# A change to a kernel

A Trainium2 kernel in Tile. Each change is traced through the code before it is run; then its result is given, and at the end why.

## The inputs

The reference program's inputs, by name, type and shape:

~~~text
L0_attn_x: float32 [1, 2048, 256]
L0_attn_W_qkv: float32 [256, 768]
L0_attn_W_o: float32 [256, 256]
L0_ffn_w_gate_up: float32 [2048, 256]
L0_ffn_w_proj: float32 [256, 1024]
L1_attn_Wq: float32 [256, 256]
L1_attn_bq: float32 [256]
L1_attn_Wk: float32 [256, 256]
L1_attn_bk: float32 [256]
L1_attn_Wv: float32 [256, 256]
L1_attn_bv: float32 [256]
L1_attn_Wo: float32 [256, 256]
L1_attn_bo: float32 [256]
L1_ffn_w_gate: float32 [256, 1024]
L1_ffn_w_up: float32 [256, 1024]
L1_ffn_w_down: float32 [1024, 256]
~~~

## The kernel

This version passes the check below. Parts that the changes do not touch are left out, as marked.

~~~python
from collections import deque
from contextlib import ExitStack
import ml_dtypes
import numpy as np
import concourse.bass as bass
import concourse.tile as tile
from concourse import mybir
from concourse._compat import with_exitstack
from concourse.masks import make_identity
F32 = mybir.dt.float32
BF16 = mybir.dt.bfloat16
AF = mybir.ActivationFunctionType
ALU = mybir.AluOpType
AX = mybir.AxisListType
PSUM = bass.MemoryType.PSUM
P = 128
S = 2048
E = 256
DC = E // P
H = 16
D = E // H
SLOT = 32
G = 4
F = 1024
FC = F // P
CH = 512
NCH = S // CH
T = CH // P
ORDER = (1, 2, 3, 0)
HALF = 64
MASK = -1.0e30
RB = D
RM = D + 1
@with_exitstack
def macaron_kernel(ctx: ExitStack, tc: tile.TileContext, a, out):
    nc = tc.nc
    cpool = ctx.enter_context(tc.tile_pool(name="const", bufs=1))
    wpool = ctx.enter_context(tc.tile_pool(name="weights", bufs=1))
    xpool = ctx.enter_context(tc.tile_pool(name="x", bufs=1))
    ps2 = ctx.enter_context(tc.tile_pool(name="ps2", bufs=2, space=PSUM))
    ps3 = ctx.enter_context(tc.tile_pool(name="ps3", bufs=3, space=PSUM))
    ps1 = ctx.enter_context(tc.tile_pool(name="ps1", bufs=1, space=PSUM))
    def ps_pair(name):
        return ps2.tile([P, 2, CH], F32, tag="pair", name=name)
    def ps_one(name):
        return ps3.tile([P, CH], F32, tag="one", name=name)
    def ps_acc(name):
        return ps1.tile([P, CH], F32, tag="acc", name=name)
# ... lines 49 to 58 left out
    xs = [xpool.tile([P, DC, CH], F32, tag=f"x{c}", name=f"x{c}") for c in range(NCH)]
    xns = [xpool.tile([P, DC, CH], F32, tag=f"xn{c}", name=f"xn{c}") for c in range(NCH)]
    def load_x(c, engine):
        engine.dma_start(
            out=xs[c], in_=a["xT"][:, c * CH : (c + 1) * CH].rearrange("(dc p) s -> p dc s", p=P)
        )
    ident = cpool.tile([P, P], F32, name="ident")
    make_identity(nc, ident)
    mask_w = cpool.tile([P, CH], BF16, name="mask_w")
# ... lines 68 to 72 left out
    half_m = cpool.tile([P, P], BF16, name="half_m")
# ... lines 74 to 76 left out
    mean_m = cpool.tile([P, P], F32, name="mean_m")
    nc.vector.memset(mean_m, 1.0 / E)
    ones_m = cpool.tile([P, P], F32, name="ones_m")
    nc.vector.memset(ones_m, 1.0)
    eps_ln = cpool.tile([P, 1], F32, name="eps_ln")
    nc.vector.memset(eps_ln, 1e-5)
    eps_rms = cpool.tile([P, 1], F32, name="eps_rms")
    nc.vector.memset(eps_rms, 4 * float(np.finfo(np.float32).eps))
    lpool = ctx.enter_context(tc.tile_pool(name="ln", bufs=1))
    ffn0_scope = ExitStack()
    w0pool = ffn0_scope.enter_context(tc.tile_pool(name="weights0", bufs=1, side="right"))
    wgu0 = w0pool.tile([P, DC, 2 * F], F32, name="wgu0")
    wp0 = w0pool.tile([P, FC, E], F32, name="wp0")
    slope4 = w0pool.tile([P, H], F32, name="slope4")
    base4 = w0pool.tile([P, NCH, H], F32, name="base4")
    alibi = w0pool.tile([P, H, T * NCH], F32, name="alibi")
    jcol = w0pool.tile([P, S // P], F32, name="jcol")
    block_of = w0pool.tile([P, P], BF16, name="block_of")
    later_block = w0pool.tile([P, P], BF16, name="later_block")
    raw_scope = ExitStack()
    rp = raw_scope.enter_context(tc.tile_pool(name="quant_raw", bufs=6))
    qp = raw_scope.enter_context(tc.tile_pool(name="quant", bufs=3))
    def quantize(i):
        if i < 4 * DC:
            n, dc = (0, 2, 1, 3)[i // DC], i % DC
            raw = rp.tile([P, 512], F32, tag="raw", name=f"raw{i}")
            nc.sync.dma_start(
                out=raw, in_=a["w_gu0"][dc * P : (dc + 1) * P, n * 512 : (n + 1) * 512]
            )
            dst = wgu0[:, dc, n * 512 : (n + 1) * 512]
        else:
            n = i - 4 * DC
            raw = rp.tile([P, 2, E], F32, tag="raw", name=f"raw{i}")
            nc.sync.dma_start(
                out=raw,
                in_=a["w_p0"][n * 2 * P : (n + 1) * 2 * P, :].rearrange("(fc p) d -> p fc d", p=P),
            )
            raw = raw.rearrange("p f d -> p (f d)")
            dst = wp0[:, 2 * n : 2 * n + 2, :].rearrange("p f d -> p (f d)")
        wb = qp.tile([P, 512], BF16, tag="wb", name=f"wb{i}")
        nc.vector.tensor_copy(wb, raw)
        aw = qp.tile([P, 512], BF16, tag="aw", name=f"aw{i}")
        nc.scalar.activation(aw, wb, AF.Abs)
        sg = qp.tile([P, 512], BF16, tag="sg", name=f"sg{i}")
        nc.scalar.activation(sg, wb, AF.Sign)
        yield
        ps = ps_one(f"psq{i}")
        nc.tensor.matmul(ps, lhsT=half_m, rhs=aw, start=True, stop=True)
        yield
        sc = qp.tile([P, 512], BF16, tag="sc", name=f"sc{i}")
        nc.vector.tensor_scalar(sc, ps, 1.0 / 64.0, 1e-8, ALU.mult, ALU.max)
        big = qp.tile([P, 512], BF16, tag="big", name=f"big{i}")
        nc.vector.scalar_tensor_tensor(big, sc, 257.0 / 512.0, aw, ALU.mult, ALU.is_lt)
        q = qp.tile([P, 512], BF16, tag="q", name=f"q{i}")
        nc.vector.tensor_tensor(q, big, sg, ALU.mult)
        wh = qp.tile([P, 512], BF16, tag="wh", name=f"wh{i}")
        nc.vector.tensor_tensor(wh, q, sc, ALU.mult)
        df = qp.tile([P, 512], BF16, tag="df", name=f"df{i}")
        nc.vector.tensor_tensor(df, wh, wb, ALU.subtract)
        wq = qp.tile([P, 512], BF16, tag="wq", name=f"wq{i}")
        nc.gpsimd.tensor_tensor(wq, wb, df, ALU.add)
        nc.scalar.copy(dst, wq)
        yield
    def load_attn(layer):
        wqkv = wpool.tile([P, DC, 3 * E], F32, tag="wqkv", name=f"wqkv{layer}")
        nc.sync.dma_start(out=wqkv, in_=a[f"w_qkv{layer}"].rearrange("(dc p) f -> p dc f", p=P))
        wo = wpool.tile([P, G // 2, E], F32, tag="wo", name=f"wo{layer}")
        nc.sync.dma_start(out=wo, in_=a[f"w_o{layer}"].rearrange("(q p) d -> p q d", p=P))
        return wqkv, wo
    background = deque()
    held = deque()
    pending = [0] * NCH
    def draw(work):
        while work and next(work[0], "end") == "end":
            work.popleft()
    def pull():
        draw(background)
    def ready(c):
        while pending[c]:
            pull()
    def root(ps, eps, scale, name):
        tt = lpool.tile([P, CH // SLOT, SLOT], F32, tag="tt", name=f"tt_{name}")
        nc.vector.transpose(tt.rearrange("p b s -> p (b s)"), ps)
        r = lpool.tile([P, CH // SLOT], F32, tag="r", bufs=2, name=f"r_{name}")
        nc.scalar.activation(r, tt[:, :, 0], AF.Sqrt, bias=eps, scale=scale)
        return r
    def spread(r, name):
        nc.vector.reciprocal(r, r)
        sd = lpool.tile([P, CH], F32, tag="sd", bufs=2, name=f"sd_{name}")
        nc.vector.transpose(
            sd.rearrange("p (b s) -> p b s", s=SLOT),
            r.unsqueeze(2).to_broadcast([P, CH // SLOT, SLOT]),
        )
        return sd
    def layernorm(c, name):
        pending[c] += 1
        def pieces():
            x, xn = xs[c], xns[c]
            s = lpool.tile([P, CH], F32, tag="s", bufs=2, name=f"s_{name}")
            nc.gpsimd.tensor_tensor(s, x[:, 0, :], x[:, 1, :], ALU.add)
            yield
            pm = ps_one(f"pm_{name}")
            nc.tensor.matmul(pm, lhsT=mean_m, rhs=s, start=True, stop=True)
            xc = lpool.tile([P, DC, CH], F32, tag="xc", name=f"xc_{name}")
            nc.vector.tensor_tensor(
                xc, x, pm.unsqueeze(1).to_broadcast([P, DC, CH]), ALU.subtract
            )
            nc.scalar.activation(xn, xc, AF.Square)
            v = lpool.tile([P, CH], F32, tag="s", bufs=2, name=f"v_{name}")
            nc.gpsimd.tensor_tensor(v, xn[:, 0, :], xn[:, 1, :], ALU.add)
            yield
            pv = ps_one(f"pv_{name}")
            nc.tensor.matmul(pv, lhsT=mean_m, rhs=v, start=True, stop=True)
            r = root(pv, eps_ln, 1.0, f"ln_{name}")
            yield
            sd = spread(r, f"ln_{name}")
            for dc in range(DC):
                nc.gpsimd.tensor_tensor(xn[:, dc, :], xc[:, dc, :], sd, ALU.mult)
            pending[c] -= 1
            yield
        return pieces()
    def gate_up(xn, wgu, f, name):
        pg = ps_pair(f"pg_{name}")
        for half in range(2):
            for dc in range(DC):
                nc.tensor.matmul(
                    pg[:, half, :],
                    lhsT=wgu[:, dc, half * F + f * P : half * F + (f + 1) * P],
                    rhs=xn[:, dc, :],
                    start=dc == 0,
                    stop=dc == DC - 1,
                )
        return pg
    def down(po, h, w, dc, fs):
        for f in fs:
            nc.tensor.matmul(
                po,
                lhsT=w[:, f, dc * P : (dc + 1) * P],
                rhs=h[:, f, :],
                start=f == 0,
                stop=f == FC - 1,
            )
    def member(xn, wgu, f, to, hp, name):
        pg = gate_up(xn, wgu, f, f"{name}_{f}")
        sl = hp.tile([P, CH], F32, tag="sl", bufs=2, name=f"sl_{name}_{f}")
        nc.scalar.activation(sl, pg[:, 0, :], AF.Silu)
        nc.vector.tensor_tensor(to, sl, pg[:, 1, :], ALU.mult)
    def steps0(c, h, hp, name):
        ss = hp.tile([P, CH], F32, tag="ss", bufs=2, name=f"ss_{name}")
        for f in range(FC):
            member(xns[c], wgu0, f, h[:, f, :], hp, name)
            if f == 0:
                nc.gpsimd.tensor_tensor(ss, h[:, f, :], h[:, f, :], ALU.mult)
            else:
                sq = hp.tile([P, CH], F32, tag="sq", bufs=2, name=f"sq_{name}_{f}")
                nc.scalar.activation(sq, h[:, f, :], AF.Square)
                nc.gpsimd.tensor_tensor(ss, ss, sq, ALU.add)
            yield
        return ss
    def tail0(c, h, ss, hp, name):
        pss = ps_one(f"pss_{name}")
        nc.tensor.matmul(pss, lhsT=ones_m, rhs=ss, start=True, stop=True)
        r = root(pss, eps_rms, 4.0 / F, f"rms_{name}")
        yield
        inv = spread(r, f"rms_{name}")
        yield
        for dc in range(DC):
            po = ps_one(f"po_{name}_{dc}")
            down(po, h, wp0, dc, range(FC))
            y = hp.tile([P, CH], F32, tag="y", bufs=2, name=f"y_{name}_{dc}")
            nc.vector.tensor_tensor(y, po, inv, ALU.mult)
            nc.gpsimd.tensor_tensor(xs[c][:, dc, :], y, xs[c][:, dc, :], ALU.add)
            yield
    def steps1(c, h, hp, name, sparse):
        for q in range(FC // 4):
            hr = hp.tile([P, 4, CH], F32, tag="hr", bufs=2, name=f"hr_{name}_{q}")
            for r in range(4):
                member(xns[c], w1[0], 4 * q + r, hr[:, r, :], hp, name)
                if r == 3:
                    sparse.append(sparsify(h[:, 4 * q : 4 * q + 4, :], hr, hp, f"{name}_{q}"))
                yield
    def sparsify(h, hr, hp, name):
        ab = hp.tile([P, 4, CH], F32, tag="ab", bufs=1, name=f"ab_{name}")
        nc.scalar.activation(ab, hr, AF.Abs)
        ge = hp.tile([P, 6, CH], BF16, tag="ge", bufs=2, name=f"ge_{name}")
        at = 0
        for m in range(3):
            n = 3 - m
            nc.vector.tensor_tensor(
                ge[:, at : at + n, :],
                ab[:, m : m + 1, :].to_broadcast([P, n, CH]),
                ab[:, m + 1 : 4, :],
                ALU.is_ge,
            )
            at += n
            if m == 0:
                yield
        ct = hp.tile([P, 4, CH], BF16, tag="ct", bufs=2, name=f"ct_{name}")
        nc.gpsimd.tensor_tensor(ct[:, 0, :], ge[:, 0, :], ge[:, 1, :], ALU.add)
        nc.gpsimd.tensor_tensor(ct[:, 0, :], ct[:, 0, :], ge[:, 2, :], ALU.add)
        nc.gpsimd.tensor_tensor(ct[:, 1, :], ge[:, 0, :], ge[:, 3, :], ALU.subtract)
        nc.gpsimd.tensor_tensor(ct[:, 1, :], ct[:, 1, :], ge[:, 4, :], ALU.subtract)
        yield
        nc.vector.tensor_tensor(ct[:, 2:4, :], ge[:, 1:3, :], ge[:, 3:5, :], ALU.add)
        nc.vector.tensor_tensor(ct[:, 2, :], ct[:, 2, :], ge[:, 5, :], ALU.subtract)
        nc.vector.tensor_tensor(ct[:, 3, :], ct[:, 3, :], ge[:, 5, :], ALU.add)
        bounds = ((2.0, ALU.is_ge), (-1.0, ALU.is_le), (0.0, ALU.is_le), (1.0, ALU.is_le))
        for r in (2, 3, 0, 1):
            bound, op = bounds[r]
            nc.vector.scalar_tensor_tensor(h[:, r, :], ct[:, r, :], bound, hr[:, r, :], op, ALU.mult)
            if r == 2:
                yield
        yield
    def tail1(c, h, name, at_end):
        pos = [ps_acc(f"po_{name}_0"), ps_one(f"po_{name}_1")]
        for fs in (range(FC // 2), range(FC // 2, FC)) if at_end else (range(FC),):
            for dc in range(DC):
                down(pos[dc], h, w1[1], dc, fs)
                if fs[-1] == FC - 1:
                    nc.vector.scalar_tensor_tensor(
                        xs[c][:, dc, :], pos[dc], 0.5, xs[c][:, dc, :], ALU.mult, ALU.add
                    )
                yield
    def feed_forwards(stages):
        with tc.tile_pool(name=f"ffn_{stages[0][1]}", bufs=1) as hp:
            tail = None
            sparse = deque()
            for s, (kind, stage, order) in enumerate(stages):
                for c in order:
                    ready(c)
                    name = f"{stage}_{c}"
                    h = hp.tile([P, FC, CH], F32, tag="h", bufs=2, name=f"h_{name}")
                    if kind == 0:
                        work = steps0(c, h, hp, name)
                    else:
                        work = steps1(c, h, hp, name, sparse)
                    for f in range(FC):
                        next(work)
                        draw(sparse)
                        if tail and f in tail[0]:
                            next(tail[1])
                            if f == tail[0][-1]:
                                tail[2]()
                                tail = None
                        quantize_on()
                        pull()
                    def done(c=c, s=s):
                        if s == len(stages) - 1:
                            ending(c, stages[s][1])
                        else:
                            background.append(layernorm(c, f"{stages[s + 1][1]}_{c}"))
                    if kind == 0:
                        try:
                            next(work)
                        except StopIteration as end:
                            tail = ((0, 1, 2, 4), tail0(c, h, end.value, hp, name), done)
                    else:
                        last = s == len(stages) - 1 and c == order[-1]
                        tail = ((4, 5), tail1(c, h, name, last), done)
            for k, _ in enumerate(tail[1]):
                while k == 1 and sparse:
                    draw(sparse)
            tail[2]()
    def attention(layer, following):
        wqkv, wo = attn_w[layer]
        VW = D + 1
        with ExitStack() as st:
            kv = st.enter_context(tc.tile_pool(name=f"kv{layer}", bufs=1))
            ap = st.enter_context(tc.tile_pool(name=f"at{layer}", bufs=2))
            kT = [
                kv.tile([P, G, CH], F32, tag=f"kT{c}", name=f"kT{layer}_{c}") for c in range(NCH)
            ]
            va = [
                kv.tile([P, T, H * VW + SLOT - VW], F32, tag=f"va{c}", name=f"va{layer}_{c}")
                for c in range(NCH)
            ]
            qtok = [kv.tile([P, H, SLOT], F32, tag=f"qt{i}", name=f"qt{layer}_{i}") for i in range(2)]
            ktok = [kv.tile([P, H, SLOT], F32, tag=f"kt{i}", name=f"kt{layer}_{i}") for i in range(2)]
            more_q = [
                kv.tile([P, T, 4, SLOT], F32, tag=f"mq{i}", name=f"mq{layer}_{i}") for i in range(2)
# ... lines 357 to 369 left out
            nc.gpsimd.memset(va[3], 1.0)
            acc = ps_acc(f"pav{layer}")
            qTs = {}
            qMs = {}
            zts = {}
            zs = {}
            def project(c, t, lo, hi):
                pp = ps_one(f"pp{layer}_{c}_{t}_{lo}")[:, 0 : hi - lo]
                for dc in range(DC):
                    nc.tensor.matmul(
                        pp,
                        lhsT=xns[c][:, dc, t * P : (t + 1) * P],
                        rhs=wqkv[:, dc, lo:hi],
                        start=dc == 0,
                        stop=dc == DC - 1,
                    )
                return pp
            def rotate(pp, lo, tt, to, name):
                raw = ap.tile([P, H, D], F32, tag="rr", bufs=2, name=f"rr{name}")
                nc.vector.tensor_tensor(
                    raw,
                    pp.rearrange("p (h d) -> p h d", d=D),
                    b_qkv[:, lo : lo + E].rearrange("p (h d) -> p h d", d=D),
                    ALU.add,
                )
                turned = ap.tile([P, H, D], F32, tag="rs", bufs=1, name=f"rs{name}")
                for o in range(2):
                    nc.gpsimd.tensor_tensor(
                        turned[:, :, o::2],
                        raw[:, :, 1 - o :: 2],
                        sin_t[:, tt, o::2].unsqueeze(1).to_broadcast([P, H, D // 2]),
                        ALU.mult,
                    )
                nc.vector.tensor_tensor(
                    raw, raw, cos_t[:, tt, :].unsqueeze(1).to_broadcast([P, H, D]), ALU.mult
                )
                nc.gpsimd.tensor_tensor(to, raw, turned, ALU.add)
            def turn(tok, to, name):
                pt = ps_one(f"pt{name}").rearrange("p (g s) -> p g s", g=G)
                for g in range(G):
                    nc.tensor.transpose(
                        pt[:, g, :],
                        tok[:, 4 * g : 4 * g + 4, :].rearrange("p h s -> p (h s)"),
                        ident,
                    )
                nc.scalar.copy(to, pt)
            def prep_kv(c):
                ready(c)
                for t in range(T):
# ... lines 419 to 423 left out
                    if layer == 0:
                        nc.gpsimd.tensor_copy(
                            kt[:, :, RB], jcol[:, tt : tt + 1].to_broadcast([P, H])
                        )
                        nc.scalar.copy(
                            kt[:, :, 0:D], pp[:, 0:E].rearrange("p (h d) -> p h d", d=D)
                        )
                        nc.scalar.copy(vs, pv)
                    else:
                        rotate(pp[:, 0:E], E, tt, kt[:, :, 0:D], f"k{tt}")
                        nc.vector.tensor_tensor(
                            vs,
                            pv,
                            b_qkv[:, 2 * E :].rearrange("p (h d) -> p h d", d=D),
                            ALU.add,
                        )
                    yield
                    if t > 0:
                        turn(ktok[(tt - 1) % 2], kT[c][:, :, (t - 1) * P : t * P], f"k{layer}_{tt - 1}")
                        yield
                turn(kt, kT[c][:, :, (T - 1) * P :], f"k{layer}_{tt}")
                done.add(("kv", c))
                yield
            def prep_q(c):
                ready(c)
                qT = ap.tile([P, G, CH], F32, tag="qT", bufs=2, name=f"qT{layer}_{c}")
                qTs[c] = qT
                for t in range(T):
# ... lines 452 to 454 left out
                    if layer == 0:
                        nc.scalar.copy(qt[:, :, 0:D], pp.rearrange("p (h d) -> p h d", d=D))
                    else:
                        rotate(pp, 0, tt, qt[:, :, 0:D], f"q{tt}")
# ... lines 459 to 466 left out
            def mx_unit(n, t, kc, slots):
                c, g = divmod(n, G)
                if n not in mxs:
                    mxs[n] = ap.tile([P, T, 4, NCH], F32, tag="mx", name=f"mx{layer}_{n}")
                mx = mxs[n]
                w = (t + 1) * P if kc == c else CH
                for hh in slots:
# ... lines 474 to 486 left out
                    else:
                        junk = ap.tile(
# ... lines 489 to 500 left out
            def mx_end(n, k):
# ... lines 502 to 504 left out
                neg = ap.tile([P, T, 4], F32, tag="neg", name=f"neg{layer}_{n}")
# ... lines 506 to 524 left out
            def mx_turn(n, k):
                c, g = divmod(n, G)
                pt = ps_one(f"ptm{layer}_{n}")
                for t in range(T):
                    nc.tensor.transpose(
                        pt[:, t * P : (t + 1) * P],
                        more_q[k % 2][:, t, :, :].rearrange("p h s -> p (h s)"),
                        ident,
                    )
                qM = ap.tile([P, CH], F32, tag="qM", bufs=2, name=f"qM{layer}_{n}")
                nc.vector.tensor_tensor(qM, pt, qTs[c][:, g, :], ALU.add)
                qMs[n] = qM
            def st_pair(n, kb, hp):
                c, g = divmod(n, G)
                kc, t = divmod(kb, T)
# ... lines 540 to 552 left out
            def exp_pair(n, kb, hp, ps):
# ... lines 554 to 567 left out
                pT = ap.tile([P, 2, CH], F32, tag="pT", bufs=5, name=f"pT{layer}_{n}_{kb}_{hp}")
# ... lines 569 to 591 left out
                return pT
            def av_part(n, kb, pTs, part):
                c, g = divmod(n, G)
                kc, t = divmod(kb, T)
# ... lines 596 to 611 left out
            def divide(n, t):
                c, g = divmod(n, G)
                q, r = divmod(g, 2)
                if (c, q) not in zts:
                    zts[c, q] = ap.tile(
                        [P, CH // SLOT, SLOT], F32, tag="zt", name=f"zt{layer}_{c}_{q}"
                    )
                yt = ap.tile([P, P // SLOT, SLOT], F32, tag="yt", bufs=3, name=f"yt{layer}_{n}_{t}")
# ... lines 620 to 622 left out
                rd = ap.tile([P, P // SLOT], F32, tag="rd", bufs=3, name=f"rd{layer}_{n}_{t}")
# ... lines 624 to 630 left out
            def turn_back(c, q):
                if q == 0:
                    zs[c] = ap.tile([P, G // 2, CH], F32, tag="z", bufs=1, name=f"z{layer}_{c}")
                nc.vector.transpose(zs[c][:, q, :], zts.pop((c, q)).rearrange("p b s -> p (b s)"))
# ... lines 635 to 657 left out
            for n in groups:
                first.append(len(slots))
                slots += [(n, kb) for kb in range((n // G + 1) * T)]
            LEAD = 3
            maxima = {}
            def put(slot, k, t, kc):
                maxima.setdefault(max(slot, -1), []).append((groups[k], k, t, kc))
            c0 = ORDER[0]
            for kc in range(c0):
                for t in range(T):
                    put(-1, 0, t, kc)
            for t in range(T):
                put(-1, 0, t, c0)
            for k in range(1, len(groups)):
                c = groups[k] // G
                at0, width = first[k - 1] - LEAD, first[k] - first[k - 1]
                for j, t in enumerate((2, 1, 0)):
                    put(at0 + j, k, t, c)
                full = [(t, kc) for kc in range(c) for t in range(T)]
                for j, (t, kc) in enumerate(full):
                    put(at0 + LEAD + j * (width - T) // len(full), k, t, kc)
                put(at0 + width - 1, k, 3, c)
            later = []
            now = [0]
            def at(steps, fn, *args):
                later.append((now[0] + steps, fn, args))
            def run_due(all_of=False):
                while True:
                    due = [x for x in later if all_of or x[0] <= now[0]]
                    if not due:
                        return
                    later.remove(due[0])
                    due[0][1](*due[0][2])
            done = set()
            preps = deque()
            def step():
                draw(preps)
            def need(*what):
                while what not in done:
                    assert preps, what
                    step()
# ... lines 699 to 702 left out
            def mx_next(unit, heads):
                n, k, t, kc = unit
                need("q", n // G)
                need("kv", kc)
                mx_unit(n, t, kc, heads)
                if 3 in heads:
                    left[n] -= 1
                    if not left[n]:
                        mx_end(n, k)
                        at(1, mx_turn, n, k)
            preps.extend((prep_kv(0), prep_q(c0)))
            need("q", c0)
            preps.extend(prep_kv(c) for c in range(1, c0 + 1))
            for unit in maxima[-1]:
                step()
                step()
                mx_next(unit, (0, 1, 2, 3))
                pull()
                now[0] += 1
                run_due()
            last = None
            def turned(n):
                if n % 2 == 1:
                    c, q = divmod(n // 2, G // 2)
                    at(2, turn_back, c, q)
                    if q == G // 2 - 1:
                        for dc in range(DC):
                            at(3 + dc, output, c, dc)
            for i, (n, kb) in enumerate(slots):
                c = n // G
                if kb == 0 and n % G == 0:
                    j = ORDER.index(c) + 1
                    if j < NCH:
                        if ORDER[j] > c:
                            preps.append(prep_kv(ORDER[j]))
                        preps.append(prep_q(ORDER[j]))
                if n not in qMs:
                    run_due(all_of=True)
                units = maxima.get(i, [])
                pTs = [None, None]
                ps = st_pair(n, kb, 1)
                if units:
                    mx_next(units[0], (0, 1))
                pTs[1] = exp_pair(n, kb, 1, ps)
                if last:
                    av_part(*last, 0)
                ps = st_pair(n, kb, 0)
                if units:
                    mx_next(units[0], (2, 3))
                pTs[0] = exp_pair(n, kb, 0, ps)
                if last:
                    av_part(*last, 1)
# ... lines 755 to 758 left out
                run_due()
                if preps and (c == c0 or i % 2):
                    step()
                else:
                    pull()
                last = (n, kb, pTs)
                now[0] += 1
# ... lines 766 to 768 left out
            run_due(all_of=True)
            background.extend(held)
            held.clear()
    def ending(c, stage):
        if stage == "f3":
            nc.sync.dma_start(
                out=out[:, c * CH : (c + 1) * CH].rearrange("(dc p) s -> p dc s", p=P), in_=xs[c]
            )
        else:
            background.append(layernorm(c, f"after_{stage}_{c}"))
    def quantizer():
        tiles = [quantize(i) for i in range(6 * DC)]
        next(tiles[0])
        next(tiles[1])
        next(tiles[0])
        for i, q in enumerate(tiles):
            next(q)
            if i + 1 < len(tiles):
                next(tiles[i + 1])
            if i + 2 < len(tiles):
                next(tiles[i + 2])
            yield
    quants = quantizer()
    def quantize_on():
        next(quants, None)
    load_x(0, nc.scalar)
    begin = layernorm(0, "f0_0")
    for k in range(4):
        next(begin)
        next(quants)
    for c in range(1, NCH):
        load_x(c, nc.scalar)
        background.append(layernorm(c, f"f0_{c}"))
    for t, k in (
        (slope4, "slope4"), (base4, "base4"), (alibi, "alibi"), (jcol, "jcol"),
        (block_of, "block_of"), (later_block, "later_block"),
    ):
        nc.gpsimd.dma_start(out=t, in_=a[k])
    attn_w = {0: load_attn(0)}
    w1 = None
    feed_forwards([(0, "f0", range(NCH))])
    raw_scope.close()
    attention(0, "f1")
    attn_w[1] = load_attn(1)
    w1pool = ctx.enter_context(tc.tile_pool(name="weights1", bufs=1))
    wgu1 = w1pool.tile([P, DC, 2 * F], F32, name="wgu1")
    nc.sync.dma_start(out=wgu1, in_=a["w_gu1"].rearrange("(dc p) f -> p dc f", p=P))
    wd1 = w1pool.tile([P, FC, E], F32, name="wd1")
    nc.sync.dma_start(out=wd1, in_=a["w_d1"].rearrange("(fc p) d -> p fc d", p=P))
    w1 = (wgu1, wd1)
    cos_t = w1pool.tile([P, S // P, D], F32, name="cos_t")
    sin_t = w1pool.tile([P, S // P, D], F32, name="sin_t")
    b_qkv = w1pool.tile([P, 3 * E], F32, name="b_qkv")
    b_o = w1pool.tile([P, DC], F32, name="b_o")
    for t, k in ((cos_t, "cos"), (sin_t, "sin"), (b_qkv, "b_qkv1"), (b_o, "b_o1")):
        nc.sync.dma_start(out=t, in_=a[k])
    feed_forwards([(0, "f1", ORDER), (1, "f2", (ORDER[0], ORDER[-1], *ORDER[1:-1]))])
    ffn0_scope.close()
    attention(1, "f3")
    feed_forwards([(1, "f3", ORDER)])
def _constants():
    f32 = np.float32
    slopes = (2.0 ** (-8.0 / np.arange(1, H + 1))).astype(f32)
    base = (np.arange(NCH) * CH + CH // 2).astype(f32)
    p = np.arange(P)[:, None, None]
    off = np.arange(T * NCH)[None, None, :]
    rel = (p + P * (off - (NCH - 1) * T) - CH // 2).astype(f32)
    theta = np.power(10000.0, -(np.arange(0, D, 2) / D)).astype(f32).repeat(2)
    angles = np.arange(S, dtype=f32)[:, None] * theta[None, :]
    sign = np.tile(np.array([-1.0, 1.0], f32), D // 2)
    b = np.arange(P)[:, None] % SLOT
    block = np.arange(P)[None, :] // SLOT
    block_of = (b == block).astype(ml_dtypes.bfloat16)
    later_block = np.where((b > block) & (b < P // SLOT), f32(MASK), f32(0))
    def by_tile(v):
        return np.ascontiguousarray(v.reshape(S // P, P, D).transpose(1, 0, 2))
    return {
        "block_of": block_of,
        "later_block": later_block.astype(ml_dtypes.bfloat16),
        "slope4": np.tile(4 * slopes, (P, 1)),
        "base4": np.tile((4 * slopes)[None, :] * base[:, None], (P, 1, 1)),
        "alibi": np.ascontiguousarray(slopes[None, :, None] * rel),
        "jcol": np.ascontiguousarray(np.arange(S, dtype=f32).reshape(S // P, P).T),
        "cos": by_tile(np.cos(angles)),
        "sin": by_tile(np.sin(angles) * sign),
    }
def _pairs(w):
    return w.reshape(G // 2, 2, 4, D, -1).transpose(0, 2, 1, 3, 4).reshape(H * D, -1)
def kernel(**inputs):
    import concourse.bacc as _bacc
# ... lines 859 to 862 left out
    def grouped(w):
        return w.reshape(FC // 4, P, 4, -1).transpose(0, 2, 1, 3).reshape(F, -1)
    arrays = {
        "xT": v["L0_attn_x"][0].T,
# ... lines 867 to 877 left out
        "b_qkv1": np.tile(
            np.concatenate([v["L1_attn_bq"], v["L1_attn_bk"], v["L1_attn_bv"]]), (P, 1)
        ),
        "w_o1": _pairs(v["L1_attn_Wo"].T),
        "b_o1": v["L1_attn_bo"].reshape(DC, P).T,
    }
    arrays.update(_constants())
    arrays = {f"in_{k}": np.ascontiguousarray(x) for k, x in arrays.items()}
    nc = _bacc.Bacc("TRN2", target_bir_lowering=False, num_devices=1)
    args = {
        k[3:]: nc.dram_tensor(k, x.shape, _mybir.dt.from_np(x.dtype), kind="ExternalInput").ap()
        for k, x in arrays.items()
    }
    out = nc.dram_tensor("out_dram", (E, S), F32, kind="ExternalOutput").ap()
    with _tile.TileContext(nc) as tc:
        macaron_kernel(tc, args, out)
    r = _run(nc, [arrays], core_ids=[0])
    return np.ascontiguousarray(r.results[0]["out_dram"].T)[None]
~~~

## The check

Each version is built for the chip and then run in the instruction-level simulator with its race detector on. The run must end, and the outputs must be finite and agree with the reference within bounds. A version can fail by a data race, a semaphore race, a deadlock, NaN or inf, wrong values, a read of memory that it has not written, or a refusal by the build. The simulator fills memory that was never written with NaN and refuses most reads of bytes that still belong to an earlier tile. Tile gives a tile its slot at its first write; tiles of one tag take their slots in the order in which the code first writes them, while other ready work may be reordered; a deadlock over slots is found when the kernel is built. The race detector takes semaphore waits and drains, with what follows from them, as order. Queue order serves between TensorE's matmuls and transposes, except in the row-tile case below; on another engine it does not order a compute instruction's write after an earlier compute instruction's read, whatever the distance. It also counts as data races, when nothing orders them, two engines on one PSUM bank and 32-partition quadrant, reads included; two matmuls from different row tiles of one tiling mode into one bank and quadrant; and two Pool instructions in which different Q7 cores both read or both write the same 16 partitions, the cores being counted from each operand's start partition. A wait on an engine's compute instruction covers its earlier compute instructions. Most reads of SBUF or PSUM bytes last written under another tensor's name are refused, padding included.

## Change 1, to the kernel above

~~~diff
--- before.py
+++ after.py
@@ -85,8 +85,8 @@
     lpool = ctx.enter_context(tc.tile_pool(name="ln", bufs=1))
     ffn0_scope = ExitStack()
     w0pool = ffn0_scope.enter_context(tc.tile_pool(name="weights0", bufs=1, side="right"))
-    wgu0 = w0pool.tile([P, DC, 2 * F], F32, name="wgu0")
-    wp0 = w0pool.tile([P, FC, E], F32, name="wp0")
+    wgu0 = w0pool.tile([P, DC, 2 * F], BF16, name="wgu0")
+    wp0 = w0pool.tile([P, FC, E], BF16, name="wp0")
     slope4 = w0pool.tile([P, H], F32, name="slope4")
     base4 = w0pool.tile([P, NCH, H], F32, name="base4")
     alibi = w0pool.tile([P, H, T * NCH], F32, name="alibi")
@@ -113,12 +113,10 @@
             )
             raw = raw.rearrange("p f d -> p (f d)")
             dst = wp0[:, 2 * n : 2 * n + 2, :].rearrange("p f d -> p (f d)")
-        wb = qp.tile([P, 512], BF16, tag="wb", name=f"wb{i}")
-        nc.vector.tensor_copy(wb, raw)
-        aw = qp.tile([P, 512], BF16, tag="aw", name=f"aw{i}")
-        nc.scalar.activation(aw, wb, AF.Abs)
-        sg = qp.tile([P, 512], BF16, tag="sg", name=f"sg{i}")
-        nc.scalar.activation(sg, wb, AF.Sign)
+        aw = qp.tile([P, 512], BF16, tag="aw", bufs=4, name=f"aw{i}")
+        nc.scalar.activation(aw, raw, AF.Abs)
+        sg = qp.tile([P, 512], BF16, tag="sg", bufs=4, name=f"sg{i}")
+        nc.scalar.activation(sg, raw, AF.Sign)
         yield
         ps = ps_one(f"psq{i}")
         nc.tensor.matmul(ps, lhsT=half_m, rhs=aw, start=True, stop=True)
@@ -127,15 +125,13 @@
         nc.vector.tensor_scalar(sc, ps, 1.0 / 64.0, 1e-8, ALU.mult, ALU.max)
         big = qp.tile([P, 512], BF16, tag="big", name=f"big{i}")
         nc.vector.scalar_tensor_tensor(big, sc, 257.0 / 512.0, aw, ALU.mult, ALU.is_lt)
+        df = qp.tile([P, 512], BF16, tag="df", name=f"df{i}")
+        nc.vector.tensor_tensor(df, sc, aw, ALU.subtract)
         q = qp.tile([P, 512], BF16, tag="q", name=f"q{i}")
         nc.vector.tensor_tensor(q, big, sg, ALU.mult)
         wh = qp.tile([P, 512], BF16, tag="wh", name=f"wh{i}")
-        nc.vector.tensor_tensor(wh, q, sc, ALU.mult)
-        df = qp.tile([P, 512], BF16, tag="df", name=f"df{i}")
-        nc.vector.tensor_tensor(df, wh, wb, ALU.subtract)
-        wq = qp.tile([P, 512], BF16, tag="wq", name=f"wq{i}")
-        nc.gpsimd.tensor_tensor(wq, wb, df, ALU.add)
-        nc.scalar.copy(dst, wq)
+        nc.vector.tensor_tensor(wh, aw, df, ALU.add)
+        nc.vector.tensor_tensor(dst, wh, q, ALU.mult)
         yield
     def load_attn(layer):
         wqkv = wpool.tile([P, DC, 3 * E], F32, tag="wqkv", name=f"wqkv{layer}")
@@ -150,7 +146,9 @@
         while work and next(work[0], "end") == "end":
             work.popleft()
     def pull():
-        draw(background)
+        for work in list(background)[:2]:
+            if next(work, "end") == "end":
+                background.remove(work)
     def ready(c):
         while pending[c]:
             pull()
@@ -168,12 +166,29 @@
             r.unsqueeze(2).to_broadcast([P, CH // SLOT, SLOT]),
         )
         return sd
+    def high(t):
+        t = t.bitcast(BF16)
+        return t.rearrange(
+            "p a (n two) -> p a n two" if len(t.shape) == 3 else "p (n two) -> p n two", two=2
+        )[..., 1]
+    def low(t):
+        t = t.bitcast(BF16)
+        return t.rearrange(
+            "p a (n two) -> p a n two" if len(t.shape) == 3 else "p (n two) -> p n two", two=2
+        )[..., 0]
+    def split(c, hp, name):
+        xn = xns[c]
+        mid = hp.tile([P, DC, CH], F32, tag="xmid", bufs=2, name=f"xm_{name}")
+        nc.vector.tensor_tensor(mid, xn, high(xn), ALU.subtract)
+        nc.vector.tensor_tensor(low(xn), mid, high(mid), ALU.subtract)
+        return high(xn), high(mid), low(xn)
     def layernorm(c, name):
         pending[c] += 1
         def pieces():
             x, xn = xs[c], xns[c]
             s = lpool.tile([P, CH], F32, tag="s", bufs=2, name=f"s_{name}")
             nc.gpsimd.tensor_tensor(s, x[:, 0, :], x[:, 1, :], ALU.add)
+            yield
             yield
             pm = ps_one(f"pm_{name}")
             nc.tensor.matmul(pm, lhsT=mean_m, rhs=s, start=True, stop=True)
@@ -184,6 +199,7 @@
             nc.scalar.activation(xn, xc, AF.Square)
             v = lpool.tile([P, CH], F32, tag="s", bufs=2, name=f"v_{name}")
             nc.gpsimd.tensor_tensor(v, xn[:, 0, :], xn[:, 1, :], ALU.add)
+            yield
             yield
             pv = ps_one(f"pv_{name}")
             nc.tensor.matmul(pv, lhsT=mean_m, rhs=v, start=True, stop=True)
@@ -216,47 +232,79 @@
                 start=f == 0,
                 stop=f == FC - 1,
             )
-    def member(xn, wgu, f, to, hp, name):
-        pg = gate_up(xn, wgu, f, f"{name}_{f}")
-        sl = hp.tile([P, CH], F32, tag="sl", bufs=2, name=f"sl_{name}_{f}")
+    def gate_up0(xp, f, name):
+        pg = ps_pair(f"pg_{name}")
+        for half in range(2):
+            for part in range(3):
+                for dc in range(DC):
+                    nc.tensor.matmul(
+                        pg[:, half, :],
+                        lhsT=wgu0[:, dc, half * F + f * P : half * F + (f + 1) * P],
+                        rhs=xp[part][:, dc, :],
+                        start=part == 0 and dc == 0,
+                        stop=part == 2 and dc == DC - 1,
+                    )
+        return pg
+    def member(pg, to, hp, name):
+        sl = hp.tile([P, CH], F32, tag="sl", bufs=2, name=f"sl_{name}")
         nc.scalar.activation(sl, pg[:, 0, :], AF.Silu)
         nc.vector.tensor_tensor(to, sl, pg[:, 1, :], ALU.mult)
-    def steps0(c, h, hp, name):
+    def steps0(c, xp, h, hp, name):
         ss = hp.tile([P, CH], F32, tag="ss", bufs=2, name=f"ss_{name}")
+        mids = [hp.tile([P, 4, CH], F32, tag="hr", bufs=4, name=f"hm_{name}_{q}") for q in range(2)]
+        def last_part(f):
+            m = mids[f // 4][:, f % 4, :]
+            nc.vector.tensor_tensor(low(h[:, f, :]), m, high(m), ALU.subtract)
         for f in range(FC):
-            member(xns[c], wgu0, f, h[:, f, :], hp, name)
+            member(gate_up0(xp, f, f"{name}_{f}"), h[:, f, :], hp, f"{name}_{f}")
+            m = mids[f // 4][:, f % 4, :]
+            nc.vector.tensor_tensor(m, h[:, f, :], high(h[:, f, :]), ALU.subtract)
             if f == 0:
                 nc.gpsimd.tensor_tensor(ss, h[:, f, :], h[:, f, :], ALU.mult)
             else:
                 sq = hp.tile([P, CH], F32, tag="sq", bufs=2, name=f"sq_{name}_{f}")
                 nc.scalar.activation(sq, h[:, f, :], AF.Square)
                 nc.gpsimd.tensor_tensor(ss, ss, sq, ALU.add)
+                last_part(f - 1)
             yield
-        return ss
-    def tail0(c, h, ss, hp, name):
+        last_part(FC - 1)
+        parts = [
+            (high(h[:, f, :]), high(mids[f // 4][:, f % 4, :]), low(h[:, f, :])) for f in range(FC)
+        ]
+        return ss, parts
+    def tail0(c, ss, parts, hp, name):
+        yield
         pss = ps_one(f"pss_{name}")
         nc.tensor.matmul(pss, lhsT=ones_m, rhs=ss, start=True, stop=True)
         r = root(pss, eps_rms, 4.0 / F, f"rms_{name}")
         yield
         inv = spread(r, f"rms_{name}")
-        yield
         for dc in range(DC):
             po = ps_one(f"po_{name}_{dc}")
-            down(po, h, wp0, dc, range(FC))
+            for f in range(FC):
+                for part in range(3):
+                    nc.tensor.matmul(
+                        po,
+                        lhsT=wp0[:, f, dc * P : (dc + 1) * P],
+                        rhs=parts[f][part],
+                        start=f == 0 and part == 0,
+                        stop=f == FC - 1 and part == 2,
+                    )
             y = hp.tile([P, CH], F32, tag="y", bufs=2, name=f"y_{name}_{dc}")
             nc.vector.tensor_tensor(y, po, inv, ALU.mult)
             nc.gpsimd.tensor_tensor(xs[c][:, dc, :], y, xs[c][:, dc, :], ALU.add)
             yield
     def steps1(c, h, hp, name, sparse):
         for q in range(FC // 4):
-            hr = hp.tile([P, 4, CH], F32, tag="hr", bufs=2, name=f"hr_{name}_{q}")
+            hr = hp.tile([P, 4, CH], F32, tag="hr", bufs=4, name=f"hr_{name}_{q}")
             for r in range(4):
-                member(xns[c], w1[0], 4 * q + r, hr[:, r, :], hp, name)
+                f = 4 * q + r
+                member(gate_up(xns[c], w1[0], f, f"{name}_{f}"), hr[:, r, :], hp, f"{name}_{f}")
                 if r == 3:
                     sparse.append(sparsify(h[:, 4 * q : 4 * q + 4, :], hr, hp, f"{name}_{q}"))
                 yield
     def sparsify(h, hr, hp, name):
-        ab = hp.tile([P, 4, CH], F32, tag="ab", bufs=1, name=f"ab_{name}")
+        ab = h
         nc.scalar.activation(ab, hr, AF.Abs)
         ge = hp.tile([P, 6, CH], BF16, tag="ge", bufs=2, name=f"ge_{name}")
         at = 0
@@ -301,25 +349,31 @@
         with tc.tile_pool(name=f"ffn_{stages[0][1]}", bufs=1) as hp:
             tail = None
             sparse = deque()
+            xp = None
             for s, (kind, stage, order) in enumerate(stages):
-                for c in order:
+                for at, c in enumerate(order):
                     ready(c)
                     name = f"{stage}_{c}"
                     h = hp.tile([P, FC, CH], F32, tag="h", bufs=2, name=f"h_{name}")
                     if kind == 0:
-                        work = steps0(c, h, hp, name)
+                        work = steps0(c, xp or split(c, hp, name), h, hp, name)
+                        xp = None
                     else:
                         work = steps1(c, h, hp, name, sparse)
                     for f in range(FC):
                         next(work)
-                        draw(sparse)
+                        pull()
                         if tail and f in tail[0]:
                             next(tail[1])
                             if f == tail[0][-1]:
                                 tail[2]()
                                 tail = None
+                        draw(sparse)
                         quantize_on()
-                        pull()
+                        if kind == 0 and f >= FC - 2 and not xp and at + 1 < NCH:
+                            b = order[at + 1]
+                            if not pending[b]:
+                                xp = split(b, hp, f"{stage}_{b}")
                     def done(c=c, s=s):
                         if s == len(stages) - 1:
                             ending(c, stages[s][1])
@@ -329,7 +383,7 @@
                         try:
                             next(work)
                         except StopIteration as end:
-                            tail = ((0, 1, 2, 4), tail0(c, h, end.value, hp, name), done)
+                            tail = ((0, 1, 2, 3), tail0(c, *end.value, hp, name), done)
                     else:
                         last = s == len(stages) - 1 and c == order[-1]
                         tail = ((4, 5), tail1(c, h, name, last), done)
@@ -778,24 +832,24 @@
             background.append(layernorm(c, f"after_{stage}_{c}"))
     def quantizer():
         tiles = [quantize(i) for i in range(6 * DC)]
-        next(tiles[0])
-        next(tiles[1])
+        for i in range(3):
+            next(tiles[i])
         next(tiles[0])
         for i, q in enumerate(tiles):
+            for ahead in (1, 3):
+                if i + ahead < len(tiles):
+                    next(tiles[i + ahead])
             next(q)
-            if i + 1 < len(tiles):
-                next(tiles[i + 1])
-            if i + 2 < len(tiles):
-                next(tiles[i + 2])
             yield
     quants = quantizer()
     def quantize_on():
         next(quants, None)
     load_x(0, nc.scalar)
     begin = layernorm(0, "f0_0")
-    for k in range(4):
+    for k in range(6):
         next(begin)
-        next(quants)
+        if k in (0, 2, 4, 5):
+            next(quants)
     for c in range(1, NCH):
         load_x(c, nc.scalar)
         background.append(layernorm(c, f"f0_{c}"))
@@ -822,7 +876,7 @@
     b_o = w1pool.tile([P, DC], F32, name="b_o")
     for t, k in ((cos_t, "cos"), (sin_t, "sin"), (b_qkv, "b_qkv1"), (b_o, "b_o1")):
         nc.sync.dma_start(out=t, in_=a[k])
-    feed_forwards([(0, "f1", ORDER), (1, "f2", (ORDER[0], ORDER[-1], *ORDER[1:-1]))])
+    feed_forwards([(0, "f1", ORDER), (1, "f2", (1, 2, 0, 3))])
     ffn0_scope.close()
     attention(1, "f3")
     feed_forwards([(1, "f3", ORDER)])
~~~

### Trace

1. Hunks in order.
- `wgu0`, `wp0` become BF16.
- `quantize` drops `wb` and `wq`; `aw` and `sg` get 4 buffers; VectorE writes `dst`.
- `pull` advances two generators.
- `high`, `low` and `split` are new, with tag `xmid` (2 buffers).
- `layernorm` gains two yields.
- `gate_up0` issues three bf16 parts; `member` takes `pg`.
- `steps0` adds `mids` (tag `hr`, 4 buffers) and writes `low(h)`; `tail0` multiplies three parts.
- `sparsify` uses `ab = h`.
- The `feed_forwards` loop is reordered and splits ahead.
- Quantizer prologue, `begin` count and f2 order change.

2. Quantizing arithmetic. With q = ±1 the old result was wb + (q·sc − wb), which is the sign times (aw + (sc − aw)); the new `wh` times `q` gives that with the same bf16 roundings. With q = 0 both give 0. `Abs` of fp32 `raw` rounds to the same magnitude as `wb` did. Values agree.

3. Quantizer order. The prologue does stage 1 of tiles 0, 1, 2 and stage 2 of tile 0. Trip i=0 does stage 2 of tile 1, stage 1 of tile 3, stage 3 of tile 0. Live `aw`: 0 to 3, four slots. Trip 5 starts tile 8, whose slot is tile 4's, finished on trip 4. Trip 11 has nothing ahead. `begin` makes four calls (k = 0, 2, 4, 5), finishing n=0 and n=2, the columns that f=0..3 need. Calls at f=0..3 finish tiles 4 to 7 before f=4; f=4..7 finish `wp0` before the first `tail0`. No weight is read early.

4. `layernorm` steps: s; empty; pm, xc, v; empty; pv, root; spread, products and `pending -= 1`. That is six `next` calls, matching `range(6)`.

5. Can two interleaved layernorms deadlock over `xc`, which has one buffer? In f0 chunk 0, f=2 writes pm1, xc1, v1, then pm2, xc2, v2. xc2 waits for the Pool products of layernorm 1, written at f=5. Those need sd1, r1, tt1, pv1 and v1. v1 precedes v2 in tag `s`, and its slot needs only pm1's matmul. pv1 is in tag `one` after pm2 and psq7, psq8: pm2 holds a slot, psq7 is freed by its own stage 3, psq8 holds another, and the third takes pv1. tt1 and r1 precede tt2 and r2. Nothing on this chain waits for xc2, so xc1 frees and layernorm 2 follows. With a tail present, `sd` has two slots, and sd of the tail holds at most one while po finishes. No cycle there.

6. `split`. `high` takes index 1 of each bf16 pair, the upper half of a little-endian word. `mid = xn − high(xn)` leaves at most 16 significant bits; `high(mid)` takes eight, and the rest fits bf16. The sum is exact. `low(xn)` is written by an instruction that reads `mid`, so its wait on the first subtraction also covers that one's read of `xn`. `low(mid)` is never used. All views carry the names `xn` and `mid`. A bf16 operand at a 2-byte offset is aligned to its element size, as the Trainium skill's SBUF page requires; both inputs share a start quadrant.

7. Is the damaged `xn` read afterwards as fp32? `split(b)` runs at f=6 or 7 only if `pending[b]` is 0, so the normalization is already written. Kind 0 then uses only the parts, and the next layernorm rewrites `xns[c]` after the tail. No reader remains.

8. `gate_up0` puts one half per bank with `start` only at part 0, dc 0, six matmuls each. `tail0` has 24 per `po`, start on the first. One group per bank is open. The PSUM page's rule on `first_mm` is kept.

9. `steps0`: `ss` (f=0) or `sq` reads h[f] before `last_part(f)`, which is written one trip later, or after f=7. Cross-engine write-after-read is a tile dependency that Tile synchronizes. `mids` use slots 0,1 then 2,3; the third chunk takes 0,1 after the first chunk's tail at f=2,3. `tail0` yields four times for (0,1,2,3), and the ninth `next(work)` delivers `(ss, parts)`.

10. `ab = h`: does the result overwrite magnitudes still needed? Draws 1 and 2 read `ab` into `ge`; draw 3 begins writing h[2], after `ct` was made from `ge`. The multiplied value is from `hr`. The `ct` dependencies put the `ge` instructions earlier. The second quarter finishes at f=2 of the next chunk, before its tail at f=4,5. The first `h` write, `Abs` at f=3, follows the f1 tail at f=3.

11. f2 order (1,2,0,3): chunk 0 of f1 ends its tail during f2 chunk 1 at f=3, which appends its layernorm; it is third now. `ready` therefore always finds work in `background`, and no chunk precedes its layernorm.

12. Space in the f1/f2 scope, bytes per partition. ffn: h 32768; sl, ss, sq, y 16384; hr 32768; xmid 8192; ge 12288; ct 8192; total 110592. wqkv and wo 8192. weights1: 16384 + 8192 + 1024 + 1024 + 3072 + 32 (b_o padded) = 29728. weights0: 8192 + 4096 + 64 + 256 + 1024 + 64 + 512 = 14208. x 32768. ln: 2048 + 128 + 4096·3 = 14464. const: 512 + 1024 + 256 + 512 + 512 + 64 = 2880. Sum 212832, against 224 − 16 = about 208 KiB. It fits, but only just. Lines 49 to 58 and 68 to 76 are left out and could hold another constant; the printed tiles fit. f0: 88 KiB of ffn plus 12 + 23 KiB of quantizing, without weights1, is lower.

13. Left-out bodies (`av_part`, `exp_pair`, `prep_kv` and others) see only the changed pace of `pull`; `ready` still enforces each layernorm.

14. Weighing: no ordering, value or slot fault follows from the printed lines. The riskiest new access is the in-place `low(xn)` and `low(h)` write, closed by its read of `mid` and by `if not pending[b]`. The main remaining doubt is the thin margin, which would be a build refusal. A pass is forecast.

Verdict before the run: it passes the check (chance of passing: 69 in 100).

### Result

The version deadlocked.

~~~text
DeadlockException: Deadlock detected!
Tile wqkv1_9630 (needed by I-9631, InstDMACopy from kernel.py::138) is waiting for a slot of tag 'wqkv' of pool 'weights' (bufs=1); all of that tag's slots are held by wqkv0_251.
Tile wo1_9632 (needed by I-9633, InstDMACopy from kernel.py::140) is waiting for a slot of tag 'wo' of pool 'weights' (bufs=1); all of that tag's slots are held by wo0_253.
Tile xc_f0_2_376 (needed by I-377, InstTensorTensor from kernel.py::196) is waiting for a slot of tag 'xc' of pool 'ln' (bufs=1); all of that tag's slots are held by xc_f0_1_369.
Tile psq8_421 (needed by I-422, InstMatmult from kernel.py::122) is waiting for a slot of tag 'one' of pool 'ps3' (bufs=3); all of that tag's slots are held by pm_f0_2_374, psq6_327, psq7_381.
If the tiles on a line above must be live at the same time, raise bufs= for their tag or give some of them another tag.
  line 946, in kernel: with _tile.TileContext(nc) as tc:
~~~

## Trying a fix

`xc_f0_2` waits for the only `xc` slot, held by `xc_f0_1`; `psq8` waits while `pm_f0_2`, `psq6` and `psq7` hold tag `one`. The new `pull` advances both layernorms in step: at f=2 each writes `pm` and `xc`, but chunk 1's products come only at f=5. They need `pv_f0_1`, written at f=4 after `psq8` in that tag. `psq6` and `psq7` are still held, so their `sc` instructions stood behind the stalled `xc_f0_2` on VectorE. Step 5 took `psq7` as free. The `wqkv1` and `wo1` lines are consequences. A second `xc` buffer costs 4096 bytes; step 12 leaves next to nothing. A repair must write the next `xc` after the previous products. This also keeps two layernorms and the tail from wanting three `r` slots of two.

~~~diff
--- before.py
+++ after.py
@@ -143,4 +143,5 @@
     held = deque()
     pending = [0] * NCH
+    xc_users = []
     def draw(work):
         while work and next(work[0], "end") == "end":
@@ -191,4 +192,7 @@
             yield
             yield
+            while xc_users:
+                yield
+            xc_users.append(c)
             pm = ps_one(f"pm_{name}")
             nc.tensor.matmul(pm, lhsT=mean_m, rhs=s, start=True, stop=True)
@@ -209,4 +213,5 @@
             for dc in range(DC):
                 nc.gpsimd.tensor_tensor(xn[:, dc, :], xc[:, dc, :], sd, ALU.mult)
+            xc_users.pop()
             pending[c] -= 1
             yield
~~~

Chunk 2's `xc` is now written at f=5, after chunk 1's products in the same `pull`, so its slot wait points only to earlier code. The holder always stays among the first two generators, so `ready` still advances, and `begin` still takes six calls. No space is added. Remaining risks are the thin margin, left-out lines, and any value or race fault in the bf16 parts that the deadlock hid; a pass is more likely than not. Chance of passing: 76 in 100.

The patched version passed the check.

The run confirms that writing the next `xc` after the previous products ends the deadlock; the patched version was not run on a chip. It cures the fault and keeps two generators per `pull`, but gives up their running in step from `pm` to the products. "A repair must write" is too strong: a second `xc` buffer, with space freed for it, would also remove that wait. That the holder stays among the first two assumes left-out lines put nothing ahead of it in `background`.

## Why change 1 failed

The deciding rule is that an engine whose instructions are issued in the code's order stops at a write that has no slot; that later VectorE work did not pass the stalled subtraction is read from the slots still held. In the passing kernel `draw(background)` finished one layernorm before starting the next, so the last reader of `xc` always came earlier in the code than its next first write.

On a chip. The build stops while the instructions are being ordered, so no program exists and nothing reaches a chip.

The trace in hindsight. Step 5 went wrong. It found the right pair of tiles, but then said "psq7 is freed by its own stage 3, psq8 holds another, and the third takes pv1". That assumed that the `tensor_scalar` reading psq7 would be scheduled while an instruction traced earlier on the same engine had no slot. It also left out psq6: its matmul is traced at f=1, but its reader only at f=2, after xc_f0_2. Counted that way, all three `one` slots are taken before psq8, and each has its reader at or after the stalled subtraction.

The same question applied to the `nc.vector.transpose` in layernorm 1's own `root` and to `spread`, which are also VectorE work traced later. "Nothing on this chain waits for xc2" therefore needed a reordering that the step never established.

Step 14's "no ordering, value or slot fault follows from the printed lines" falls with step 5. The doubt it named instead, the space, is not what the message reports. Step 12's total of 212832 recounts correctly from the printed tiles, and the patched version, which adds no tile, passed the build.

To carry over. When a change interleaves generators that share a tag, check whether a tile's first write is traced before the last reader of the tile whose slot it needs. If so, and the blocked engine's instructions are issued in the code's order, do not rely on later-traced work of that engine to free that slot, or any slot of another tag that its release needs.
